# A change to a kernel

A Trainium2 kernel in raw Bass. Each change is traced through the code before it is run; then its result is given, and at the end why.

## The inputs

The reference program's inputs, by name, type and shape:

~~~text
x: float32 [8, 256, 256]
ctx_1024: float32 [8, 256, 256]
L0_attn_Wqkv: float32 [256, 768]
L0_attn_bqkv: float32 [768]
L0_attn_Wout: float32 [256, 256]
L0_attn_bout: float32 [256]
L0_xattn_Wq: float32 [256, 256]
L0_xattn_bq: float32 [256]
L0_xattn_Wk: float32 [256, 256]
L0_xattn_bk: float32 [256]
L0_xattn_Wv: float32 [256, 256]
L0_xattn_bv: float32 [256]
L0_xattn_Wo: float32 [256, 256]
L0_xattn_bo: float32 [256]
L0_ffn_W1: float32 [1024, 256]
L0_ffn_b1: float32 [1024]
L0_ffn_W2: float32 [256, 1024]
L0_ffn_b2: float32 [256]
L1_attn_W_write: float32 [256, 256]
L1_attn_W_read: float32 [256, 256]
L1_attn_decay: float32 [4]
L1_attn_log_alpha: float32 [4]
L1_xattn_W_qa: float32 [8, 256, 256]
L1_xattn_b_qa: float32 [8, 256]
L1_xattn_W_ka: float32 [8, 256, 256]
L1_xattn_b_ka: float32 [8, 256]
L1_xattn_W_va: float32 [8, 256, 256]
L1_xattn_b_va: float32 [8, 256]
L1_xattn_W_qt: float32 [8, 256, 256]
L1_xattn_b_qt: float32 [8, 256]
L1_xattn_W_kt: float32 [8, 256, 256]
L1_xattn_b_kt: float32 [8, 256]
L1_xattn_W_vt: float32 [8, 256, 256]
L1_xattn_b_vt: float32 [8, 256]
L1_xattn_W_o: float32 [8, 256, 256]
L1_xattn_b_o: float32 [8, 256]
L1_xattn_W_ffn: float32 [8, 256, 256]
L1_xattn_b_ffn: float32 [8, 256]
L1_xattn_gamma: float32 [8, 256]
L1_xattn_beta: float32 [8, 256]
L1_xattn_gating_factor: float32 [8]
L1_ffn_Wg: float32 [256, 8]
L1_ffn_bg: float32 [8]
L1_ffn_W1: float32 [8, 256, 1024]
L1_ffn_W2: float32 [8, 1024, 256]
L1_ffn_W3: float32 [8, 256, 1024]
~~~

## The kernel

This version passes the check below. Parts that the changes do not touch are left out, as marked.

~~~python
import numpy as np
import concourse.bass as bass
from concourse import mybir
from concourse.alu_op_type import AluOpType as ALU
from contextlib import ExitStack
F32 = mybir.dt.float32
BF16 = mybir.dt.bfloat16
ACT = mybir.ActivationFunctionType
AX = mybir.AxisListType
P = 128
BATCH = 8
T = 256
D = 256
NT = T // P
NC = D // P
STREAMS = 2
EPS = 1e-5
H0 = 16
DH0 = D // H0
HC = P // DH0
M = 64
LM = T // M
PAIRS = H0 // 2
PINV_ITERS = 6
BR = 3
VW = DH0 + 1
# ... lines 27 to 33 left out
H2 = 8
HD2 = D // H2
VW2 = HD2 + 1
KT2 = 2 * T // P
# ... lines 38 to 48 left out
        tensor, _, emptied, k = self.turn[name]
# ... lines 50 to 53 left out
        tensor, filled, _, k = self.turn[name]
# ... lines 55 to 57 left out
    def await_emptied(self, eng, name):
        _, _, emptied, k = self.turn[name]
        eng.wait_ge(emptied, k)
    def filled(self, name):
        return self.turn[name][1]
    def emptied(self, name):
        return self.turn[name][2]
# ... lines 65 to 106 left out
          (421, 475), (422, 479), (423, PERIOD))
def place(bat, stage):
# ... lines 109 to 121 stand in the diff
    n = int(np.prod(shape))
    n = n if kind == F32 else (n + 1) // 2
    return n + n % 2
def words_before(table, name):
    names = list(table)
    return words_of({n: table[n] for n in names[:names.index(name)]})
def words_of(table):
    return sum(words(kind, shape) for kind, *shape in table.values())
def carve(arena, sizes):
    at, out = 0, {}
    for name, (kind, *shape) in sizes.items():
        n = int(np.prod(shape))
        w = words(kind, shape)
        v = arena[:, at:at + w]
        if kind == BF16:
            v = v.bitcast(BF16)
        v = v[:, 0:n]
        if len(shape) == 2:
            v = v.rearrange("p (a b) -> p a b", a=shape[0])
        if len(shape) == 3:
            v = v.rearrange("p (a b c) -> p a b c", a=shape[0], b=shape[1])
        if len(shape) == 4:
            v = v.rearrange("p (a b c d) -> p a b c d", a=shape[0], b=shape[1], c=shape[2])
        out[name] = v
        at += w
# ... lines 147 to 159 stand in the diff
TERMS = ((HIGH, HIGH), (HIGH, LOW), (LOW, HIGH))
# ... lines 161 to 188 stand in the diff
STACK = 3 * HD2 + 1
MATRICES = {"qkv": 3 * D, "out": D, "dq": D, "dk": D, "dv": D, "do": D, "ff1": FF, "mw": D, "mr": D,
            "qa": D, "ka": D, "va": D, "qt": D, "kt": D, "vt": D,
# ... lines 192 to 195 left out
ROWS = ("v0", "o0", "dv", "do", "ff2", "va", "vt", "go", "gf")
# ... lines 197 to 220 left out
    on = np.stack([np.ones((P, H0)), p[:, None] % 2 == heads // 8, p[:, None] % 4 == heads // 4], 2)
# ... lines 222 to 237 left out
    at = [[0, i, g] for i, g in enumerate(programs)]
    while at:
        at.sort(key=lambda d: (d[0], d[1]))
# ... lines 241 to 246 left out
def layers_kernel(nc, a):
    ctx = ExitStack()
    with ctx:
# ... lines 250 to 252 left out
        def sem(name):
            if name not in sems:
                sems[name] = ctx.enter_context(nc.semaphore(name))
            return sems[name]
# ... lines 257 to 270 left out
        whole_rows, rows = side_by_side("rows", {n: D for n in ROWS})
# ... lines 272 to 293 left out
        st = []
        psum = [ctx.enter_context(nc.psum_tensor(f"bank{i}", [P, 512], F32)) for i in range(8)]
        for s in range(STREAMS):
            arena = arenas[s]
            v = {"x": sb(f"x{s}", [P, NT, D]), "y": sb(f"y{s}", [P, NT, D]), "res": sb(f"res{s}", [P, NT, D]),
                 "xz": sb(f"xz{s}", [P, NC, T + 1]), "ctx": sb(f"ctx{s}", [P, NC, T]),
                 "st": sb(f"st{s}", [P, NT, 6]), "mv": sb(f"mv{s}", [P, NT, 2]),
                 "ve": sb(f"ve{s}", [P, NT]), "rstd": sb(f"rstd{s}", [P, NT])}
            for key, table in (("n", NYSTROM), ("d", DILATED), ("f", FFN), ("r", MEMORY), ("g", GATED)):
# ... lines 303 to 310 stand in the diff
                v[key]["o"], v[key]["oT"] = v[key]["q"], v[key]["k"]
            st.append(v)
        st = [{**st[bat % STREAMS],
               "bk": BankTurns([psum[4 * (bat % STREAMS) + i] for i in range(4)],
                               [sem(f"bank_filled{bat % STREAMS}_{i}") for i in range(4)],
                               [sem(f"bank_emptied{bat % STREAMS}_{i}") for i in range(4)], bank_order(), bat // STREAMS)}
              for bat in range(BATCH)]
# ... lines 318 to 362 left out
                def link(ins):
                    nonlocal n
                    n += 1
                    ins.then_inc(step, 1)
                    dve.wait_ge(step, n)
# ... lines 368 to 416 left out
        def pe_tokens(pe, bat, name, w, col, x, chunks=NC):
            b = st[bat]["bk"].claim(pe, name)
            for t in range(NT):
                for c in range(chunks):
# ... lines 421 to 452 stand in the diff
            yield 0
# ... lines 454 to 461 left out
            pe.wait_ge(sem(f"n_landmarks{s}"), due("n_landmarks", bat, 1))
# ... lines 463 to 467 left out
            pe.wait_ge(sem(f"n_half{s}"), due("n_half", bat, 4))
# ... lines 469 to 483 left out
            pe.wait_ge(sem(f"n_neg{s}"), due("n_neg", bat, 1))
# ... lines 485 to 512 left out
            pe.wait_ge(sem(f"n_a{s}"), due("n_a", bat, 1))
            for g in range(2):
                b = bk.claim(pe, f"n_aT_{g}")
                for p in range(4):
                    for r in HALVES:
# ... lines 518 to 531 stand in the diff
                b = bk.claim(pe, f"{name}_{g}")
# ... lines 533 to 543 left out
            for i in range(PINV_ITERS):
                yield 6 + 2 * i
                end = i == PINV_ITERS - 1
                cols = slice(M, M + DH0) if end else slice(0, M + DH0)
# ... lines 548 to 561 left out
            pe.wait_ge(sem(f"n_answers{s}"), due("n_answers", bat, 1))
# ... lines 563 to 571 stand in the diff
            bk.await_emptied(pe, "n_o1")
# ... lines 573 to 578 left out
        def dve_nystrom(dve, bat, link):
# ... lines 580 to 589 left out
            dve.tensor_reduce(n["qs"][:], n["q"][:].rearrange("p c (m l) -> p c m l", l=LM), axis=AX.X, op=ALU.add)
            bk.await_emptied(dve, "n_k")
            link(dve.tensor_reduce(n["ks"][:], n["k"][:].rearrange("p c (m l) -> p c m l", l=LM), axis=AX.X, op=ALU.add))
            for c in range(NC):
                m = hmask[:, HC:2 * HC, None].to_broadcast([P, HC, M])
                dve.tensor_tensor(n["qlm"][:, c], n["qs"][:, c, None, :].to_broadcast([P, HC, M]), m, ALU.mult)
# ... lines 596 to 603 stand in the diff
            link(dve.tensor_reduce(n["mx2"][:], b3, axis=AX.X, op=ALU.max))
            dve.tensor_tensor(n["a"][:], b3, n["mx2"][:, :, None].to_broadcast([P, PAIRS, M]), ALU.subtract)\
# ... lines 606 to 619 left out
            dve.wait_ge(sem(f"n_zeros{s}"), due("n_zeros", bat, 1))
            dve.tensor_scalar(n["neg"][:, 0:2, 0:H0], n["mx1"][:], -1.0, None, ALU.mult)
            dve.tensor_scalar(n["neg"][:, 2, 0:PAIRS], n["mx3"][:], -1.0, None, ALU.mult).then_inc(sem(f"n_neg{s}"), 1)
            yield 2
            dve.wait_ge(sem(f"n_exp2{s}"), due("n_exp2", bat, 1))
            link(dve.tensor_reduce(n["sum2"][:], n["a"][:], axis=AX.X, op=ALU.add))
# ... lines 626 to 633 stand in the diff
            for u in range(2):
                last = dve.reciprocal(n["ry"][u * M:(u + 1) * M, :], y[u * M:(u + 1) * M, :, u * VW + DH0])
# ... lines 636 to 641 left out
            def part(b, width):
# ... lines 643 to 648 left out
            for i in range(PINV_ITERS):
# ... lines 650 to 655 left out
                    dve.scalar_tensor_tensor(n["wt"][:, q], n["jt"][:, q], -7.0 / CS[i],
                                             eyes[:, None, i * M:(i + 1) * M].to_broadcast([P, 4, M]), ALU.mult, ALU.add)\
# ... lines 658 to 660 left out
                    dve.wait_ge(sem(f"n_shift{s}"), due("n_shift", bat, 2 * i + g + 1))
                    b = bk.await_filled(dve, f"n_qt{i}_{g}")
                    dve.tensor_tensor(n["st"][:, q], part(b, M), n["wt"][:, q], ALU.add)\
                        .then_inc(bk.emptied(f"n_qt{i}_{g}"), 1)
                yield 7 + 2 * i
                for g in range(2):
                    q = slice(4 * g, 4 * g + 4)
                    cols = slice(M, M + DH0) if end else slice(0, M + DH0)
# ... lines 669 to 673 left out
                    dve.scalar_tensor_tensor(n["jz"][:, q, cols], part(b, cols.stop - cols.start), back,
                                             n["jz"][:, q, cols], ALU.mult, ALU.add)\
                        .then_inc(bk.emptied(f"n_rw{i}_{g}"), 1)
            yield 18
            for g in range(2):
                bk.await_emptied(dve, f"n_rw{PINV_ITERS - 1}_{g}")
# ... lines 680 to 690 stand in the diff
                b = bk.await_filled(dve, f"n_o{t}")
                o = b[:, 0:H0 * VW].rearrange("p (h w) -> p h w", w=VW)
                link(dve.reciprocal(n["ro"][:, t, :], o[:, :, DH0]))
# ... lines 694 to 698 left out
        def act_nystrom(act, bat):
# ... lines 700 to 710 left out
            act.copy(n["kb"][:], n["k"][:]).then_inc(sem(f"n_half{s}"), 1)
            act.wait_ge(sem(f"n_landmarks{s}"), due("n_landmarks", bat, 1))
            act.copy(n["klmb"][:], n["klm"][:]).then_inc(sem(f"n_half{s}"), 1)
            act.copy(n["qlmb"][:], n["qlm"][:]).then_inc(sem(f"n_half{s}"), 1)
            yield 1
            bk.await_emptied(act, "n_sim2")
            act.activation(n["a"][:], n["a"][:], ACT.Exp).then_inc(sem(f"n_exp2{s}"), 1)
            yield 2
            b = bk.await_filled(act, "n_negT")
# ... lines 720 to 729 stand in the diff
                act.copy(n["aT"][:, 4 * g:4 * g + 4], b[:, 0:4 * M].rearrange("p (a m) -> p a m", m=M))\
# ... lines 731 to 736 left out
            for i in range(PINV_ITERS):
                yield 6 + 2 * i
                cols = slice(M, M + DH0) if i == PINV_ITERS - 1 else slice(0, M + DH0)
# ... lines 740 to 746 left out
            act.copy(n["oT"][:].rearrange("p c t -> p (c t)"), b[:]).then_inc(bk.emptied("n_oT"), 1)
            yield 28
            act_norm(act, bat, "n_xT")
        def pool_nystrom(pool, bat):
            s, v, bk = bat % STREAMS, st[bat], st[bat]["bk"]
# ... lines 752 to 771 stand in the diff
                               op=ALU.add).then_inc(sem(f"res{s}"), 1)
# ... lines 773 to 798 left out
        def pool_norm(pool, bat, key):
            s, v = bat % STREAMS, st[bat]
            pool.wait_ge(sem(f"variance{key}_{s}"), due("variance", bat, 1))
            pool.tensor_tensor(out=v["rstd"][:], in0=v["ve"][:], in1=NEGH[:], op=ALU.pow)\
                .then_inc(sem(f"rstd{key}_{s}"), 1)
        def pe_norm(pe, bat, key, name):
            s = bat % STREAMS
            pe.wait_ge(sem(f"x{key}_{s}"), due("x", bat, 1))
            pe_transposes(pe, bat, name, st[bat]["x"])
        def act_norm(act, bat, name):
# ... lines 809 to 817 stand in the diff
            yield 100
# ... lines 819 to 826 left out
            for c in range(NC):
                yield 110 + 10 * c
                pe.wait_ge(sem(f"d_keys_half{s}"), due("d_keys_half", bat, 1))
                pe.wait_ge(sem(f"d_queries_high{s}"), due("d_queries_high", bat, 1 + c))
# ... lines 831 to 841 left out
                pe.wait_ge(sem(f"d_neg{s}"), due("d_neg", bat, 1 + c))
# ... lines 843 to 848 left out
                pe.wait_ge(sem(f"d_queries_low{s}"), due("d_queries_low", bat, 1 + c))
                bk.await_emptied(pe, f"d_negT{c}")
                pe.wait_ge(sem(f"d_klow{s}"), due("d_klow", bat, 1))
                for i in range(6):
# ... lines 853 to 860 left out
                    for j in range(heads):
                        pe.matmul(b[:, j * width:(j + 1) * width], sel16[:, c * HC + h + j, :], n["negT"][:, k:NT, :],
                                  start=False, stop=False)
                        last = pe.matmul(b[:, j * width:j * width + P], identb[:], consts["below"][:], start=False,
# ... lines 865 to 882 stand in the diff
            pe_transposes(pe, bat, "d_oT", n["o"])
# ... lines 884 to 888 left out
        def dve_dilated(dve, bat, link):
# ... lines 890 to 893 left out
            for m in range(NC):
                last = dve.tensor_scalar(n["q"][:, m, :], b[:, m * T:(m + 1) * T], bias["dq"][:, m:m + 1],
                                         float(DH0) ** -0.5, ALU.add, ALU.mult)
# ... lines 897 to 904 stand in the diff
                    bk.await_done(dve, f"d_s{c - 1}_5")
                else:
                    bk.await_emptied(dve, "d_q")
                    link(dve.tensor_copy(n["qh"], n["q"][:]))
                dve.tensor_tensor(n["qmb"][:], n["qh"][:, c, None, :].to_broadcast([P, HC, T]),
                                  hmask[:, 0:HC, None].to_broadcast([P, HC, T]), ALU.mult)\
                    .then_inc(sem(f"d_queries_high{s}"), 1)
                if c == 0:
                    dve.tensor_tensor(n["ql"], n["q"][:], n["qh"], ALU.subtract).then_inc(sem(f"d_low{s}"), 1)
                    dve.wait_ge(sem(f"d_keys_half{s}"), due("d_keys_half", bat, 1))
                    dve.tensor_tensor(n["kl"], n["k"][:], n["kb"][:], ALU.subtract).then_inc(sem(f"d_klow{s}"), 1)
# ... lines 916 to 924 left out
                dve.wait_ge(sem(f"d_v{s}"), due("d_v", bat, 1))
                if c:
# ... lines 927 to 935 stand in the diff
                    bk.await_emptied(dve, f"d_o{c}_{t}")
            dve.tensor_scalar(n["s"][:].rearrange("p t h b -> p (t h b)"),
                              n["n"][:].rearrange("p t h b w -> p (t h b) w")[:, :, DH0], TINY, None, ALU.max)\
                .then_inc(sem(f"d_sum{s}"), 1)
            valid = consts["valid"][:].rearrange("p (h b) -> p h b", b=BR)[:, None].to_broadcast([P, NT, H0, BR])
# ... lines 941 to 945 left out
            dve.wait_ge(sem(f"d_sum{s}"), due("d_sum", bat, 1))
            dve.reciprocal(n["rc"][:], n["s"][:])
            dve.wait_ge(sem(f"d_sum{s}"), due("d_sum", bat, 2))
# ... lines 949 to 970 left out
        def act_dilated(act, bat):
# ... lines 972 to 976 left out
                last = act.activation(n["k"][:, m, :], b[:, m * T:(m + 1) * T], ACT.Identity, bias=bias["dk"][:, m:m + 1])
# ... lines 978 to 987 stand in the diff
                act.copy(n["negT"][:].rearrange("p a b -> p (a b)"), b[:, 0:P].bitcast(BF16))\
                    .then_inc(bk.emptied(f"d_negT{c}"), 1)
# ... lines 990 to 998 stand in the diff
                    b = bk.await_filled(act, f"d_o{c}_{t}")
                    act.copy(n["n"][:, t, c * HC:(c + 1) * HC].rearrange("p h b w -> p (h b w)"), b[:, 0:HC * BR * VW])\
                        .then_inc(bk.emptied(f"d_o{c}_{t}"), 1)
            yield 130
            act.wait_ge(sem(f"d_sum{s}"), due("d_sum", bat, 1))
            act.activation(n["ls"][:], n["s"][:], ACT.Ln).then_inc(sem(f"d_sum{s}"), 1)
# ... lines 1005 to 1009 left out
        def pool_dilated(pool, bat):
# ... lines 1011 to 1014 left out
            pool.tensor_tensor(out=v["res"][:], in0=v["x"][:], in1=rows["do"][:, None, :].to_broadcast([P, NT, D]),
# ... lines 1016 to 1028 stand in the diff
                    bk.await_done(pool, f"d_s{c - 1}_5")
                pool.wait_ge(sem(f"d_low{s}"), due("d_low", bat, 1))
                pool.tensor_tensor(out=n["qml"][:], in0=n["ql"][:, c, None, :].to_broadcast([P, HC, T]),
                                   in1=hmask[:, 0:HC, None].to_broadcast([P, HC, T]), op=ALU.mult)\
# ... lines 1033 to 1043 stand in the diff
        def pe_ffn(pe, bat):
            s, v, bk = bat % STREAMS, st[bat], st[bat]["bk"]
# ... lines 1046 to 1129 left out
        def dve_memory(dve, bat, link):
# ... lines 1131 to 1133 left out
            for i in range(4):
                b = bk.await_filled(dve, f"r_s{i}")
                out, table, t = (n["s0"], dec0, T) if i < 2 else (n["s1"], dec1, P)
# ... lines 1137 to 1150 left out
        def pe_gated(pe, bat):
# ... lines 1152 to 1163 left out
            pe.wait_ge(sem(f"g_high{s}"), due("g_high", bat, len(ROPES)))
# ... lines 1165 to 1174 left out
            pe.wait_ge(sem(f"g_neg{s}"), due("g_neg", bat, 1))
            b = bk.claim(pe, "g_negT")
            bb = b[:, 0:P].bitcast(BF16)
            for t in range(NT):
                last = pe.transpose(bb[0:H2, t * P:(t + 1) * P], n["neg"][:, t, :], identb[:])
# ... lines 1180 to 1191 stand in the diff
                    last.then_inc(sem(f"g_weights_used{s}"), 1)
            for h in range(H2):
# ... lines 1194 to 1200 stand in the diff
                    for j in range(NT):
                        last = pe.matmul(b[:, j * T:(j + 1) * T], n["stack"][0:STACK, i, h, j * P:(j + 1) * P],
                                         n["stack"][0:STACK, 2 + i, h, :], start=True, stop=True)
                    last.then_inc(bk.filled(f"g_s{h}_{i}"), 1)
# ... lines 1205 to 1221 left out
        def dve_gated(dve, bat, link):
# ... lines 1223 to 1225 left out
            for i, (key, _, _, sin) in enumerate(ROPES):
                yield 400 + i / 6
                bk.await_emptied(dve, "g_" + key)
# ... lines 1229 to 1232 left out
                dve.wait_ge(sem(f"g_cos{s}"), due("g_cos", bat, i + 1))
                dve.tensor_tensor(n["sum"][:, i % 2], n["sum"][:, i % 2], rot, ALU.add).then_inc(sem(f"g_sum{s}"), 1)
# ... lines 1235 to 1242 stand in the diff
                    yield 401 + (2 * h + t) / 16
# ... lines 1244 to 1247 left out
            for h in (H2 - 2, H2 - 1):
# ... lines 1249 to 1264 stand in the diff
                o = b[:, 0:H2 * VW2].rearrange("p (h w) -> p h w", w=VW2)
                link(dve.reciprocal(n["ro"][:, t, :], o[:, :, HD2]))
# ... lines 1267 to 1283 left out
        def act_gated(act, bat):
# ... lines 1285 to 1287 left out
            def high(i):
                act.wait_ge(sem(f"g_sum{s}"), due("g_sum", bat, i + 1))
                act.copy(n["hl"][:, HIGH, i], n["sum"][:, i % 2].rearrange("p c t -> p (c t)"))\
                    .then_inc(sem(f"g_high{s}"), 1)
            for i, (key, _, _, _) in enumerate(ROPES):
                yield 400 + i / 6
                b = bk.await_filled(act, "g_" + key)
                if i >= 2:
                    act.wait_ge(sem(f"g_sum{s}"), due("g_sum", bat, i - 1))
# ... lines 1297 to 1299 left out
                last.then_inc(bk.emptied("g_" + key), 1)
                if i:
# ... lines 1302 to 1330 stand in the diff
            yield 421
# ... lines 1332 to 1336 left out
        def pool_gated(pool, bat):
# ... lines 1338 to 1344 left out
                pool.wait_ge(sem(f"g_high{s}"), due("g_high", bat, i + 1))
                pool.tensor_tensor(out=n["hl"][:, LOW, i], in0=n["sum"][:, i % 2].rearrange("p c t -> p (c t)"),
                                   in1=n["hl"][:, HIGH, i], op=ALU.subtract).then_inc(sem(f"g_low{s}"), 1)
            for i, (key, _, cos, _) in enumerate(ROPES):
                yield 400 + i / 6
                bk.await_emptied(pool, "g_" + key)
                if i >= 2:
                    pool.wait_ge(sem(f"g_low{s}"), due("g_low", bat, i - 1))
                pool.tensor_tensor(out=n["sum"][:, i % 2], in0=n["feat"][:, i % 2],
                                   in1=tables[cos][:, None, :].to_broadcast([P, NC, T]), op=ALU.mult)\
                    .then_inc(sem(f"g_cos{s}"), 1)
                if i:
                    low(i - 1)
# ... lines 1358 to 1375 stand in the diff
            pool_norm(pool, bat, "5")
# ... lines 1377 to 1396 left out
                sp.wait_ge(sem(f"g_low{s}"), due("g_low", bat, i + 2))
# ... lines 1398 to 1431 left out
        def sp_weights(sp):
            for j in range(len(pieces) + 2):
                yield spread[min(j, len(pieces) - 1)]
                if j < len(pieces):
                    which, name, c, cols = pieces[j]
# ... lines 1437 to 1440 left out
                if j >= 2:
                    which, name, c, cols = pieces[j - 2]
# ... lines 1443 to 1489 left out
                def link(ins):
                    nonlocal links
                    links += 1
                    ins.then_inc(dve_link, 1)
                    dve.wait_ge(dve_link, links)
# ... lines 1495 to 1535 left out
def experts_kernel(nc, a):
    ctx = ExitStack()
    with ctx:
        def sb(name, shape, dt=F32):
            return ctx.enter_context(nc.sbuf_tensor(name, shape, dt))
        def sem(name):
            return ctx.enter_context(nc.semaphore(name))
# ... lines 1543 to 1603 left out
        FE = HF // P
# ... lines 1605 to 1639 left out
                def link(ins):
                    nonlocal n
                    n += 1
                    ins.then_inc(step, 1)
                    dve.wait_ge(step, n)
# ... lines 1645 to 1714 left out
        with nc.Block() as block:
# ... lines 1716 to 1725 left out
            def _(sp):
                def rows(i, u):
# ... lines 1728 to 1731 left out
                def weights(dst, src, e, u, loaded):
# ... lines 1733 to 1755 left out
            def _(pe):
# ... lines 1757 to 1764 left out
                def hidden(i, u):
                    pe.wait_ge(te[u], i + 2)
                    pe.wait_ge(wl[u], i * 64 + 64)
                    for f in range(FE):
                        b = f % 4
                        pe.wait_ge(hr[b], i * 4 + 2 * u + f // 4 + 1)
                        for col, w in ((0, w1[u]), (SLOTS, w3[u])):
                            terms = [(c, *term) for c in range(NC) for term in TERMS]
# ... lines 1773 to 1776 left out
                def answer(i, u):
# ... lines 1778 to 1781 left out
                    for t in range(ST):
                        terms = [(f, *term) for f in range(FE) for term in TERMS]
# ... lines 1784 to 1799 left out
            def _(act):
# ... lines 1801 to 1803 left out
                def high(i, u, f):
# ... lines 1805 to 1894 left out
                def link(ins):
                    nonlocal n
                    n += 1
                    ins.then_inc(summed, 1)
                    dve.wait_ge(summed, n)
# ... lines 1900 to 1926 left out
def lay_out(i):
    f = lambda n: np.asarray(i[n])
    e = 3
    cols = lambda b: np.ascontiguousarray(b.reshape(-1, P).T)
# ... lines 1931 to 1984 left out
~~~

## The check

Each version is built for the chip and then run in the instruction-level simulator with its race detector on. The run must end, and the outputs must be finite and agree with the reference within bounds. A version can fail by a data race, a semaphore race, a deadlock, NaN or inf, wrong values, a read of memory that it has not written, or a refusal by the build. The simulator fills memory that was never written with NaN and refuses most reads of bytes that still belong to an earlier tile.

## Change 1, to the kernel above

~~~diff
--- before.py
+++ after.py
@@ -109,13 +109,11 @@
     within = float(np.interp(stage, [s for s, _ in PLACES], [p for _, p in PLACES]))
     return (bat // STREAMS) * PERIOD + within
 PER_BATCH = {"input_turned": 16, "input": 16, "context": 16, "stored": 16, "res": 5, "variance": 1, "rstd": 1, "x": 1,
-             "n_landmarks": 1, "n_half": 4, "n_neg": 1, "n_values": 2, "n_weights_high": 8,
-             "n_weights_split": 8, "n_shift": 2 * PINV_ITERS, "n_zeros": 1, "n_exp2": 1, "n_a": 1, "n_answers": 1,
+             "n_landmarks": 1, "n_half": 4, "n_neg": 1, "n_shift": 2 * PINV_ITERS, "n_zeros": 1, "n_exp2": 1, "n_a": 1, "n_answers": 1,
              "n_vones": 1, "n_gz": 1,
-             "d_keys_half": 1, "d_queries_high": 2, "d_neg": 2, "d_queries_low": 2, "d_klow": 1, "d_values": 3,
-             "d_weights_high": 12, "d_weights_split": 12, "d_o": 1, "d_low": 1, "d_v": 1, "d_sum": 2,
-             "g_high": 4, "g_neg": 1, "g_split": 8, "g_weights_used": 6, "g_stacked": 16 * 27, "g_values": 2,
-             "g_cos": 4, "g_sum": 4, "g_low": 4, "g_high_second": 8, "g_high_first": 8}
+             "d_keys_half": 1, "d_queries_high": 2, "d_neg": 2, "d_queries_low": 2, "d_klow": 1, "d_values": 2, "d_o": 1, "d_low": 1, "d_v": 1, "d_sum": 2,
+             "g_high": 4, "g_neg": 1, "g_weights_used": 6, "g_stacked": 16 * 27, "g_ones": 1,
+             "g_cos": 4, "g_sum": 4, "g_low": 4}
 def due(name, bat, count):
     return bat // STREAMS * PER_BATCH[name] + count
 def words(kind, shape):
@@ -147,13 +145,12 @@
     return out, at
 NYSTROM = {
     "q": (F32, NC, T), "k": (F32, NC, T), "qb": (BF16, NC, T), "kb": (BF16, NC, T),
-    "v": (BF16, 2 * NT, H0, VW), "qs": (F32, NC, M), "ks": (F32, NC, M), "kl": (F32, NC, M),
+    "v": (F32, NT, H0, VW), "qs": (F32, NC, M), "ks": (F32, NC, M), "kl": (F32, NC, M),
     "qlm": (F32, NC, HC, M), "klm": (F32, NC, HC, M), "qlmb": (BF16, NC, HC, M), "klmb": (BF16, NC, HC, M),
     "mx1": (F32, NT, H0), "mx3": (F32, PAIRS), "mx2": (F32, PAIRS), "sum2": (F32, PAIRS), "rs2": (F32, PAIRS),
     "neg": (BF16, 3, P), "negT": (BF16, 3, P),
-    "a": (F32, PAIRS, M), "ry": (F32, PAIRS), "z2": (F32, PAIRS, DH0), "g": (BF16, 2, PAIRS, 2 * VW),
-    "ro": (F32, NT, H0), "e": (F32, 2, 2 * T),
-    "e1": (BF16, 2, PAIRS, T), "e3": (BF16, 2 * NT, NC, HC * M),
+    "a": (F32, PAIRS, M), "ry": (F32, PAIRS), "g": (F32, PAIRS, 2 * VW),
+    "ro": (F32, NT, H0), "e1": (F32, PAIRS, T), "e3": (F32, NT, NC, HC * M),
 }
 HIGH, LOW = 0, 1
 HALVES = (slice(0, M), slice(M, P))
@@ -161,28 +158,28 @@
 SQUARE, WIDE = (F32, PAIRS, M), (F32, PAIRS, M + DH0)
 PINV = {
     "q": {"qw": WIDE, "st": SQUARE}, "qlm": {"jz": WIDE}, "klm": {"aT": SQUARE, "jt": SQUARE}, "qlmb": {"az": WIDE},
-    "e3": {"wt": SQUARE}, "e": {"v32": (F32, NT, D)},
+    "e3": {"wt": SQUARE},
 }
 CS = [3.25 ** i for i in range(PINV_ITERS + 1)]
 DILATED = {
-    "q": (F32, NC, T), "k": (F32, NC, T), "kb": (BF16, NC, T), "v": (BF16, 2 * NT, H0, BR * VW),
-    "kl": (BF16, NC, T), "ql": (BF16, NC, T), "qh": (BF16, NC, T), "qml": (BF16, HC, T), "qmb": (BF16, HC, T), "p0": (BF16, 2, HC, T), "p1": (BF16, 2, HC, P), "e": (F32, 2, 2 * T),
+    "q": (F32, NC, T), "k": (F32, NC, T), "kb": (BF16, NC, T), "v": (F32, NT, H0, BR * VW),
+    "kl": (BF16, NC, T), "ql": (BF16, NC, T), "qh": (BF16, NC, T), "qml": (BF16, HC, T), "qmb": (BF16, HC, T),
+    "p0": (F32, HC, T), "p1": (F32, HC, P),
     "mx": (F32, NT, H0), "neg": (BF16, NT, P), "negT": (BF16, NT, P),
     "s": (F32, NT, H0, BR), "ls": (F32, NT, H0, BR), "isz": (F32, NT, H0, BR), "w": (F32, NT, H0, BR),
     "rc": (F32, NT, H0, BR), "lm": (F32, NT, H0), "rz": (F32, NT, H0),
     "n": (F32, NT, H0, BR, VW),
 }
-DILATED_UNDER = {"e": {"v32": (F32, NT, D)}}
 FFN = {"h": (F32, FC, T)}
 MEMORY = {"v": (F32, NT, D), "s0": (F32, H1, T), "s1": (F32, H1, P), "r": (F32, NC, T)}
 GATED = {
     "hl": (BF16, 2, 4, NC * T), "rot": (F32, 2, NC, T),
     "stack": (BF16, 4, H2, T),
-    "p": (BF16, 4, KT2, T), "e": (F32, 2, 2, T), "v": (BF16, 2, KT2, H2, VW2),
+    "p": (F32, 2, KT2, T), "v": (F32, KT2, H2, VW2),
     "mx": (F32, NT, H2), "neg": (BF16, NT, H2), "negT": (BF16, NT, P), "ro": (F32, NT, H2),
 }
 GATED_UNDER = {
-    "p": {"feat": (F32, 2, NC, T), "sum": (F32, 2, NC, T)}, "e": {"v32": (F32, KT2, D)},
+    "p": {"feat": (F32, 2, NC, T), "sum": (F32, 2, NC, T)},
     "hl": {"o": (F32, NT, D), "oT": (F32, NC, T), "u": (F32, NT, D), "n": (F32, NT, D)},
     "rot": {"nT": (F32, NC, T), "f": (F32, NT, D)},
 }
@@ -303,8 +300,6 @@
                 v[key], _ = carve(arena[:], table)
             for under, table in PINV.items():
                 v["n"].update(carve(arena[:, words_before(NYSTROM, under):], table)[0])
-            for under, table in DILATED_UNDER.items():
-                v["d"].update(carve(arena[:, words_before(DILATED, under):], table)[0])
             for under, table in GATED_UNDER.items():
                 v["g"].update(carve(arena[:, words_before(GATED, under):], table)[0])
             for key in "nd":
@@ -421,32 +416,16 @@
                     last = pe.matmul(b[:, t * D:(t + 1) * D], x[:, c, t * P:(t + 1) * P], w[:, c, col:col + D],
                                      start=c == 0, stop=c == chunks - 1)
             last.then_inc(st[bat]["bk"].filled(name), 1)
-        def act_weights_high(act, bat, key, names, highs, stage, before=0):
-            s, bk, e = bat % STREAMS, st[bat]["bk"], st[bat][key]["e"]
-            high, split = sem(f"{key}_weights_high{s}"), sem(f"{key}_weights_split{s}")
-            def make_high(i):
-                bk.await_emptied(act, names[i])
-                act.copy(highs[i], e[:, i % 2]).then_inc(high, 1)
+        def act_exponentials(act, bat, names, weights, stage):
+            bk = st[bat]["bk"]
             for i, name in enumerate(names):
                 yield stage + i / len(names)
                 b = bk.await_filled(act, name)
-                if before + i >= 2:
-                    act.wait_ge(split, due(f"{key}_weights_split", bat, before + i - 1))
-                act.activation(e[:, i % 2], b[:], ACT.Exp).then_inc(bk.emptied(name), 1)
-                if i:
-                    make_high(i - 1)
-            yield stage + 1
-            make_high(len(names) - 1)
-        def dve_weights_low(dve, bat, key, highs, lows, stage, before=0):
-            s, e = bat % STREAMS, st[bat][key]["e"]
-            for i in range(len(highs)):
-                yield stage + (i + 1) / len(highs)
-                dve.wait_ge(sem(f"{key}_weights_high{s}"), due(f"{key}_weights_high", bat, before + i + 1))
-                dve.tensor_tensor(lows[i], e[:, i % 2], highs[i], ALU.subtract)\
-                    .then_inc(sem(f"{key}_weights_split{s}"), 1)
-        def nystrom_weights(n, part):
-            return [n["e1"][:, part, 2 * i:2 * i + 2, :].rearrange("p a t -> p (a t)") for i in range(4)] + \
-                   [n["e3"][:, part * NT + t, c, :] for t in range(NT) for c in range(NC)]
+                act.activation(weights[i], b[:], ACT.Exp).then_inc(bk.emptied(name), 1)
+        NYSTROM_SCORES = [f"n_s1_{i}" for i in range(4)] + [f"n_s3_{t}{c}" for t in range(NT) for c in range(NC)]
+        def nystrom_weights(n):
+            return [n["e1"][:, 2 * i:2 * i + 2, :].rearrange("p a t -> p (a t)") for i in range(4)] + \
+                   [n["e3"][:, t, c, :] for t in range(NT) for c in range(NC)]
         def pe_nystrom(pe, bat):
             s, v, bk = bat % STREAMS, st[bat], st[bat]["bk"]
             n, x = v["n"], x_of(bat)
@@ -518,14 +497,15 @@
                         last = pe.matmul(b[r, p * M:(p + 1) * M], n["az"][r, 4 * g + p, 0:M], ident[r, r], start=True, stop=True)
                 last.then_inc(bk.filled(f"n_aT_{g}"), 1)
             b = bk.claim(pe, "n_y")
-            pe.wait_ge(sem(f"n_values{s}"), due("n_values", bat, 2))
-            pe.wait_ge(sem(f"n_weights_split{s}"), due("n_weights_split", bat, 8))
+            pe.wait_ge(sem(f"n_vones{s}"), due("n_vones", bat, 1))
+            bk.await_emptied(pe, "n_v")
+            for name in NYSTROM_SCORES:
+                bk.await_emptied(pe, name)
             for p in range(PAIRS):
-                terms = [(t, *term) for t in range(NT) for term in TERMS]
-                for j, (t, w, x) in enumerate(terms):
+                for t in range(NT):
                     last = pe.matmul(b[:, p * 2 * VW:(p + 1) * 2 * VW],
-                                     n["e3"][:, w * NT + t, p // 4, (p % 4) * P:(p % 4 + 1) * P],
-                                     n["v"][:, x * NT + t, 2 * p:2 * p + 2, :], start=j == 0, stop=j == len(terms) - 1)
+                                     n["e3"][:, t, p // 4, (p % 4) * P:(p % 4 + 1) * P],
+                                     n["v"][:, t, 2 * p:2 * p + 2, :], start=t == 0, stop=t == NT - 1)
             last.then_inc(bk.filled("n_y"), 1)
             yield 5
             def products(name, g, lhs, rhs, width):
@@ -563,9 +543,8 @@
             for t in range(NT):
                 b = bk.claim(pe, f"n_o{t}")
                 for p in range(PAIRS):
-                    for j, (w, x) in enumerate(TERMS):
-                        last = pe.matmul(b[:, p * 2 * VW:(p + 1) * 2 * VW], n["e1"][:, w, p, t * P:(t + 1) * P],
-                                         n["g"][:, x, p, :], start=j == 0, stop=j == len(TERMS) - 1)
+                    last = pe.matmul(b[:, p * 2 * VW:(p + 1) * 2 * VW], n["e1"][:, p, t * P:(t + 1) * P],
+                                     n["g"][:, p, :], start=True, stop=True)
                 last.then_inc(bk.filled(f"n_o{t}"), 1)
             yield 26
             bk.await_emptied(pe, "n_o0")
@@ -596,8 +575,9 @@
                 dve.tensor_tensor(n["klm"][:, c], n["ks"][:, c, None, :].to_broadcast([P, HC, M]), m, ALU.mult)
             dve.tensor_scalar(n["kl"][:], n["ks"][:], 1.0 / LM, None, ALU.mult).then_inc(sem(f"n_landmarks{s}"), 1)
             b = bk.await_filled(dve, "n_v")
-            dve.tensor_tensor(n["v32"], b[:].rearrange("p (t d) -> p t d", t=NT),
-                              rows["v0"][:, None, :].to_broadcast([P, NT, D]), ALU.add).then_inc(bk.emptied("n_v"), 1)
+            dve.tensor_tensor(n["v"][:, :, :, 0:DH0], b[:].rearrange("p (t h d) -> p t h d", t=NT, h=H0),
+                              rows["v0"].rearrange("p (h d) -> p h d", h=H0)[:, None].to_broadcast([P, NT, H0, DH0]),
+                              ALU.add).then_inc(bk.emptied("n_v"), 1)
             yield 1
             b = bk.await_filled(dve, "n_sim2")
             b3 = b[:].rearrange("p (a m) -> p a m", m=M)
@@ -626,8 +606,6 @@
             link(dve.reciprocal(n["rs2"][:], n["sum2"][:]))
             dve.tensor_tensor(n["az"][:, :, 0:M], n["a"][:], n["rs2"][:, :, None].to_broadcast([P, PAIRS, M]), ALU.mult)\
                 .then_inc(sem(f"n_a{s}"), 1)
-            yield 3
-            yield from dve_weights_low(dve, bat, "n", nystrom_weights(n, HIGH), nystrom_weights(n, LOW), 3)
             yield 4
             b = bk.await_filled(dve, "n_y")
             y = b[:, 0:PAIRS * 2 * VW].rearrange("p (a w) -> p a w", w=2 * VW)
@@ -680,11 +658,7 @@
             dve.wait_ge(sem(f"n_vones{s}"), due("n_vones", bat, 1))
             own = [(r, slice(u * VW, u * VW + DH0)) for u, r in enumerate(HALVES)]
             for r, cols in own:
-                last = dve.tensor_scalar(n["g"][r, HIGH, :, cols], n["jz"][r, :, M:M + DH0], CS[PINV_ITERS], None, ALU.mult)
-            link(last)
-            for r, cols in own:
-                last = dve.scalar_tensor_tensor(n["g"][r, LOW, :, cols], n["jz"][r, :, M:M + DH0], CS[PINV_ITERS],
-                                                n["g"][r, HIGH, :, cols], ALU.mult, ALU.subtract)
+                last = dve.tensor_scalar(n["g"][r, :, cols], n["jz"][r, :, M:M + DH0], CS[PINV_ITERS], None, ALU.mult)
             last.then_inc(sem(f"n_answers{s}"), 1)
             yield 25
             for t in range(NT):
@@ -720,10 +694,7 @@
             act.copy(n["negT"][:].rearrange("p a b -> p (a b)"), b[:, 0:3 * P // 2].bitcast(BF16))\
                 .then_inc(bk.emptied("n_negT"), 1)
             yield 3
-            act.wait_ge(sem(f"n_values{s}"), due("n_values", bat, 2))
-            yield from act_weights_high(act, bat, "n", [f"n_s1_{i}" for i in range(4)] +
-                                        [f"n_s3_{t}{c}" for t in range(NT) for c in range(NC)],
-                                        nystrom_weights(n, HIGH), 3)
+            yield from act_exponentials(act, bat, NYSTROM_SCORES, nystrom_weights(n), 3)
             yield 4
             for g in range(2):
                 b = bk.await_filled(act, f"n_aT_{g}")
@@ -752,20 +723,11 @@
             n = v["n"]
             yield 0
             pool.memset(n["neg"][:], 0.0).then_inc(sem(f"n_zeros{s}"), 1)
-            pool.memset(n["v"][:, 0:NT, :, DH0], 1.0)
-            pool.memset(n["v"][:, NT:2 * NT, :, DH0], 0.0)
+            pool.memset(n["v"][:, :, :, DH0], 1.0)
             pool.memset(n["g"][:], 0.0).then_inc(sem(f"n_gz{s}"), 1)
             pool.wait_ge(sem(f"n_gz{s}"), due("n_gz", bat, 1))
-            pool.memset(n["g"][0:M, HIGH, :, DH0], 1.0)
-            pool.memset(n["g"][M:P, HIGH, :, VW + DH0], 1.0).then_inc(sem(f"n_vones{s}"), 1)
-            pool.wait_ge(sem(f"n_vones{s}"), due("n_vones", bat, 1))
-            yield 0.6
-            bk.await_emptied(pool, "n_v")
-            v32 = n["v32"].rearrange("p t (h d) -> p t h d", h=H0)
-            pool.tensor_copy(n["v"][:, 0:NT, :, 0:DH0], v32).then_inc(sem(f"n_values{s}"), 1)
-            pool.wait_ge(sem(f"n_values{s}"), due("n_values", bat, 1))
-            pool.tensor_tensor(out=n["v"][:, NT:2 * NT, :, 0:DH0], in0=v32, in1=n["v"][:, 0:NT, :, 0:DH0],
-                               op=ALU.subtract).then_inc(sem(f"n_values{s}"), 1)
+            pool.memset(n["g"][0:M, :, DH0], 1.0)
+            pool.memset(n["g"][M:P, :, VW + DH0], 1.0).then_inc(sem(f"n_vones{s}"), 1)
             yield 18
             pool.wait_ge(sem(f"input{s}"), due("input", bat, 16))
             pool.tensor_tensor(out=v["res"][:], in0=v["x"][:], in1=rows["o0"][:, None, :].to_broadcast([P, NT, D]),
@@ -809,9 +771,9 @@
             s, v, bk = bat % STREAMS, st[bat], st[bat]["bk"]
             b = bk.await_filled(act, name)
             act.copy(x_of(bat), b[:].rearrange("p (c t) -> p c t", c=NC)).then_inc(bk.emptied(name), 1)
-        def dilated_weights(n, part):
-            return [n["p0"][:, part, 2 * i:2 * i + 2, :].rearrange("p h t -> p (h t)") for i in range(4)] + \
-                   [n["p1"][:, part, 4 * i:4 * i + 4, :].rearrange("p h t -> p (h t)") for i in range(2)]
+        def dilated_weights(n):
+            return [n["p0"][:, 2 * i:2 * i + 2, :].rearrange("p h t -> p (h t)") for i in range(4)] + \
+                   [n["p1"][:, 4 * i:4 * i + 4, :].rearrange("p h t -> p (h t)") for i in range(2)]
         def pe_dilated(pe, bat):
             s, v, bk = bat % STREAMS, st[bat], st[bat]["bk"]
             n, x = v["d"], x_of(bat)
@@ -865,18 +827,17 @@
                                          stop=j == heads - 1)
                     last.then_inc(bk.filled(f"d_s{c}_{i}"), 1)
                 yield 113 + 10 * c
-                pe.wait_ge(sem(f"d_values{s}"), due("d_values", bat, 3))
-                pe.wait_ge(sem(f"d_weights_split{s}"), due("d_weights_split", bat, 6 * (c + 1)))
+                pe.wait_ge(sem(f"d_values{s}"), due("d_values", bat, 2))
+                for i in range(6):
+                    bk.await_emptied(pe, f"d_s{c}_{i}")
                 for t in range(NT):
                     yield 113 + 10 * c + t / 4
                     b = bk.claim(pe, f"d_o{c}_{t}")
                     for h in range(HC):
                         out = b[:, h * BR * VW:(h + 1) * BR * VW]
-                        terms = [(k, *term) for k in range(t + 1) for term in TERMS]
-                        for j, (k, w, x) in enumerate(terms):
-                            weights = n["p1"][:, w, h, :] if k else n["p0"][:, w, h, t * P:(t + 1) * P]
-                            last = pe.matmul(out, weights, n["v"][:, x * NT + k, c * HC + h, :],
-                                             start=j == 0, stop=j == len(terms) - 1)
+                        for k in range(t + 1):
+                            weights = n["p1"][:, h, :] if k else n["p0"][:, h, t * P:(t + 1) * P]
+                            last = pe.matmul(out, weights, n["v"][:, k, c * HC + h, :], start=k == 0, stop=k == t)
                     last.then_inc(bk.filled(f"d_o{c}_{t}"), 1)
             yield 131
             pe.wait_ge(sem(f"d_o{s}"), due("d_o", bat, 1))
@@ -897,8 +858,9 @@
             last.then_inc(bk.emptied("d_q"), 1)
             yield 106
             b = bk.await_filled(dve, "d_v")
-            dve.tensor_tensor(n["v32"], b[:].rearrange("p (t d) -> p t d", t=NT),
-                              rows["dv"][:, None, :].to_broadcast([P, NT, D]), ALU.add).then_inc(bk.emptied("d_v"), 1)
+            dve.tensor_tensor(n["v"][:, :, :, 0:DH0], b[:].rearrange("p (t h d) -> p t h d", t=NT, h=H0),
+                              rows["dv"].rearrange("p (h d) -> p h d", h=H0)[:, None].to_broadcast([P, NT, H0, DH0]),
+                              ALU.add).then_inc(bk.emptied("d_v"), 1)
             for c in range(NC):
                 yield 110 + 10 * c
                 if c:
@@ -927,9 +889,6 @@
                     bk.await_done(dve, f"d_negT{c - 1}")
                 dve.tensor_scalar(n["neg"][:, :, c * HC:(c + 1) * HC], n["mx"][:, :, c * HC:(c + 1) * HC], -1.0, None,
                                   ALU.mult).then_inc(sem(f"d_neg{s}"), 1)
-                yield 112 + 10 * c
-                yield from dve_weights_low(dve, bat, "d", dilated_weights(n, HIGH), dilated_weights(n, LOW),
-                                           112 + 10 * c, 6 * c)
             yield 130
             for c in range(NC):
                 for t in range(NT):
@@ -978,10 +937,6 @@
             last.then_inc(bk.emptied("d_k"), 1)
             bk.await_emptied(act, "d_k")
             act.copy(n["kb"][:], n["k"][:]).then_inc(sem(f"d_keys_half{s}"), 1)
-            yield 106
-            bk.await_emptied(act, "d_v")
-            act.copy(n["v"].rearrange("p t h (b w) -> p t h b w", b=BR)[:, 0:NT, :, 0, 0:DH0],
-                     n["v32"].rearrange("p t (h d) -> p t h d", h=H0)).then_inc(sem(f"d_values{s}"), 1)
             for c in range(NC):
                 yield 111 + 10 * c
                 b = bk.await_filled(act, f"d_negT{c}")
@@ -990,9 +945,7 @@
                 yield 112 + 10 * c
                 if c:
                     bk.await_done(act, f"d_o{c - 1}_1")
-                act.wait_ge(sem(f"d_values{s}"), due("d_values", bat, 2))
-                yield from act_weights_high(act, bat, "d", [f"d_s{c}_{i}" for i in range(6)], dilated_weights(n, HIGH),
-                                            112 + 10 * c, 6 * c)
+                yield from act_exponentials(act, bat, [f"d_s{c}_{i}" for i in range(6)], dilated_weights(n), 112 + 10 * c)
                 yield 113 + 10 * c
                 for t in range(NT):
                     yield 113 + 10 * c + t / 4
@@ -1016,13 +969,7 @@
                                op=ALU.add).then_inc(sem(f"res{s}"), 1)
             pool.memset(n["neg"][:], 0.0).then_inc(sem(f"d_v{s}"), 1)
             v4 = n["v"].rearrange("p t h (b w) -> p t h b w", b=BR)
-            v32 = n["v32"].rearrange("p t (h d) -> p t h d", h=H0)
-            pool.memset(v4[:, 0:NT, :, 0, DH0], 1.0)
-            pool.memset(v4[:, NT:2 * NT, :, 0, DH0], 0.0)
-            yield 106
-            pool.wait_ge(sem(f"d_values{s}"), due("d_values", bat, 1))
-            pool.tensor_tensor(out=v4[:, NT:2 * NT, :, 0, 0:DH0], in0=v32, in1=v4[:, 0:NT, :, 0, 0:DH0],
-                               op=ALU.subtract).then_inc(sem(f"d_values{s}"), 1)
+            pool.memset(v4[:, :, :, 0, DH0], 1.0).then_inc(sem(f"d_values{s}"), 1)
             for c in range(NC):
                 yield 110 + 10 * c
                 if c:
@@ -1033,11 +980,12 @@
                     .then_inc(sem(f"d_queries_low{s}"), 1)
                 if c == 0:
                     yield 111
-                    pool.wait_ge(sem(f"d_values{s}"), due("d_values", bat, 2))
+                    pool.wait_ge(sem(f"d_values{s}"), due("d_values", bat, 1))
+                    bk.await_emptied(pool, "d_v")
                     valid = consts["valid"][:].rearrange("p (h b) -> p h b", b=BR)
                     for br in range(1, BR):
                         last = pool.tensor_tensor(out=v4[:, :, :, br, :], in0=v4[:, :, :, 0, :],
-                                                  in1=valid[:, None, :, br, None].to_broadcast([P, 2 * NT, H0, VW]), op=ALU.mult)
+                                                  in1=valid[:, None, :, br, None].to_broadcast([P, NT, H0, VW]), op=ALU.mult)
                     last.then_inc(sem(f"d_values{s}"), 1)
             yield 132
             pool_norm(pool, bat, "1")
@@ -1180,12 +1128,11 @@
             last.then_inc(bk.filled("g_negT"), 1)
             def values(h):
                 for i in range(2):
-                    pe.wait_ge(sem(f"g_split{i}_{s}"), due("g_split", bat, h + 1))
+                    bk.await_emptied(pe, f"g_s{h}_{i}")
                 for t in range(NT):
-                    terms = [(k, w, x) for k in range(KT2) for w, x in ((HIGH, HIGH), (HIGH, LOW), (LOW, HIGH))]
-                    for j, (k, w, x) in enumerate(terms):
-                        last = pe.matmul(o[t][:, h * VW2:(h + 1) * VW2], n["p"][:, 2 * (h % 2) + w, k, t * P:(t + 1) * P],
-                                         n["v"][:, x, k, h, :], start=j == 0, stop=j == len(terms) - 1)
+                    for k in range(KT2):
+                        last = pe.matmul(o[t][:, h * VW2:(h + 1) * VW2], n["p"][:, h % 2, k, t * P:(t + 1) * P],
+                                         n["v"][:, k, h, :], start=k == 0, stop=k == KT2 - 1)
                     if h == H2 - 1:
                         last.then_inc(bk.filled(f"g_o{t}"), 1)
                 if h < H2 - 2:
@@ -1194,7 +1141,9 @@
                 yield 410 + h
                 if h == 0:
                     pe.wait_ge(sem(f"g_stacked{s}"), due("g_stacked", bat, 16 * STACKED))
-                    pe.wait_ge(sem(f"g_values{s}"), due("g_values", bat, 2))
+                    pe.wait_ge(sem(f"g_ones{s}"), due("g_ones", bat, 1))
+                    for key in ("va", "vt"):
+                        bk.await_emptied(pe, "g_" + key)
                     o = [bk.claim(pe, f"g_o{t}") for t in range(NT)]
                 for i in range(2):
                     b = bk.claim(pe, f"g_s{h}_{i}")
@@ -1235,8 +1184,9 @@
             for i, k in enumerate(("va", "vt")):
                 yield 400 + (4 + i) / 6
                 b = bk.await_filled(dve, "g_" + k)
-                dve.tensor_tensor(n["v32"][:, 2 * i:2 * i + 2, :], b[:].rearrange("p (t d) -> p t d", t=NT),
-                                  rows[k][:, None, :].to_broadcast([P, NT, D]), ALU.add).then_inc(bk.emptied("g_" + k), 1)
+                dve.tensor_tensor(n["v"][:, 2 * i:2 * i + 2, :, 0:HD2], b[:].rearrange("p (t h d) -> p t h d", t=NT, h=H2),
+                                  rows[k].rearrange("p (h d) -> p h d", h=H2)[:, None].to_broadcast([P, NT, H2, HD2]),
+                                  ALU.add).then_inc(bk.emptied("g_" + k), 1)
             yield 401
             for h in range(H2):
                 for t in range(NT):
@@ -1249,16 +1199,6 @@
                 for t in range(NT):
                     bk.await_emptied(dve, f"g_m{h}_{t}")
             dve.tensor_scalar(n["neg"][:], n["mx"][:], -1.0, None, ALU.mult).then_inc(sem(f"g_neg{s}"), 1)
-            for h in range(H2):
-                yield 410 + h
-                w = n["p"][:, 2 * (h % 2):2 * (h % 2) + 2]
-                bk.await_emptied(dve, f"g_s{h}_1")
-                if h >= 2:
-                    dve.wait_ge(sem(f"g_weights_used{s}"), due("g_weights_used", bat, h - 1))
-                dve.tensor_copy(w[:, HIGH, 2:4, :], n["e"][:, 1]).then_inc(sem(f"g_high_second{s}"), 1)
-                dve.wait_ge(sem(f"g_high_second{s}"), due("g_high_second", bat, h + 1))
-                dve.tensor_tensor(w[:, LOW, 2:4, :], n["e"][:, 1], w[:, HIGH, 2:4, :], ALU.subtract)\
-                    .then_inc(sem(f"g_split1_{s}"), 1)
             yield 418
             for t in range(NT):
                 b = bk.await_filled(dve, f"g_o{t}")
@@ -1302,29 +1242,18 @@
                     high(i - 1)
             yield 400 + 4 / 6
             high(len(ROPES) - 1)
-            yield 401
-            bk.await_emptied(act, "g_va")
-            bk.await_emptied(act, "g_vt")
-            act.copy(n["v"][:, HIGH, :, :, 0:HD2], n["v32"].rearrange("p k (h d) -> p k h d", h=H2))\
-                .then_inc(sem(f"g_values{s}"), 1)
             yield 402
             b = bk.await_filled(act, "g_negT")
             act.copy(n["negT"][0:H2].rearrange("p a b -> p (a b)"), b[0:H2, 0:P].bitcast(BF16))\
                 .then_inc(bk.emptied("g_negT"), 1)
             for h in range(H2):
                 yield 410 + h
-                if h == 0:
-                    act.wait_ge(sem(f"g_values{s}"), due("g_values", bat, 2))
+                if h >= 2:
+                    act.wait_ge(sem(f"g_weights_used{s}"), due("g_weights_used", bat, h - 1))
                 for i in range(2):
                     b = bk.await_filled(act, f"g_s{h}_{i}")
-                    if h:
-                        act.wait_ge(sem(f"g_split{i}_{s}"), due("g_split", bat, h))
-                    act.activation(n["e"][:, i], b[:].rearrange("p (k t) -> p k t", t=T), ACT.Exp)\
+                    act.activation(n["p"][:, h % 2, 2 * i:2 * i + 2, :], b[:].rearrange("p (k t) -> p k t", t=T), ACT.Exp)\
                         .then_inc(bk.emptied(f"g_s{h}_{i}"), 1)
-                bk.await_emptied(act, f"g_s{h}_0")
-                if h >= 2:
-                    act.wait_ge(sem(f"g_weights_used{s}"), due("g_weights_used", bat, h - 1))
-                act.copy(n["p"][:, 2 * (h % 2) + HIGH, 0:2, :], n["e"][:, 0]).then_inc(sem(f"g_high_first{s}"), 1)
             yield 419
             b = bk.await_filled(act, "g_oT")
             act.copy(n["oT"][:].rearrange("p c t -> p (c t)"), b[:]).then_inc(bk.emptied("g_oT"), 1)
@@ -1358,18 +1287,7 @@
             yield 400 + 4 / 6
             low(len(ROPES) - 1)
             yield 401
-            v32 = n["v32"].rearrange("p k (h d) -> p k h d", h=H2)
-            pool.memset(n["v"][:, HIGH, :, :, HD2], 1.0)
-            pool.memset(n["v"][:, LOW, :, :, HD2], 0.0)
-            pool.wait_ge(sem(f"g_values{s}"), due("g_values", bat, 1))
-            pool.tensor_tensor(out=n["v"][:, LOW, :, :, 0:HD2], in0=v32, in1=n["v"][:, HIGH, :, :, 0:HD2],
-                               op=ALU.subtract).then_inc(sem(f"g_values{s}"), 1)
-            for h in range(H2):
-                yield 410 + h
-                w = n["p"][:, 2 * (h % 2):2 * (h % 2) + 2]
-                pool.wait_ge(sem(f"g_high_first{s}"), due("g_high_first", bat, h + 1))
-                pool.tensor_tensor(out=w[:, LOW, 0:2, :], in0=n["e"][:, 0], in1=w[:, HIGH, 0:2, :], op=ALU.subtract)\
-                    .then_inc(sem(f"g_split0_{s}"), 1)
+            pool.memset(n["v"][:, :, :, HD2], 1.0).then_inc(sem(f"g_ones{s}"), 1)
             yield 420
             pool_norm(pool, bat, "4")
             yield 422
~~~

### Trace

1. Hunks in order.
- `PER_BATCH`: drops the split counters; `d_values` 3→2; adds `g_ones` 1.
- `NYSTROM`: `v`, `g`, `e1`, `e3` become F32; `z2` and `e` go.
- `PINV`, `DILATED`, `GATED`: `v32` and `e` go; `v`, `p0`, `p1`, `p` become F32.
- The carve of `DILATED_UNDER` goes.
- `act_exponentials` replaces the two split helpers.
- PE `n_y`, `n_o{t}`: fp32 matmuls; `n_y` gets new waits.
- DVE writes `v` and `g` directly.
- ACT and Pool Nystrom lose `n_values`.
- Dilated PE, DVE, ACT, Pool: same scheme on `d_values`, `d_v`, `d_s{c}_{i}`.
- Gated PE, DVE, ACT, Pool: `g_ones`, `g_va`, `g_vt`, `g_s{h}_{i}`, `g_weights_used`.

2. Arena words.
- Nystrom `v` stays 544 at 1536. `g` stays 272 and moves 6632→6504. `e1` lies at 6808..8856 and `e3` at 8856..10904 (old end 12056).
- Dilated `v` stays 1632, `p0` 2048, `p1` 1024. `mx` moves to 8800 and `neg` to 8832; the end is 11264.
- Gated `p` stays 2048 at 7168. `v` (1056) moves to 9216..10272.
All three tables shrink. `wt` (512) still fits under `e3`; `feat` + `sum` = 2048 still fill `p`. No printed line names `z2`, `e` or `v32` any more.

3. Meaning of `await_emptied`. It is `eng.wait_ge(emptied, k)`. ACT calls `bk.await_emptied(act, "d_k")` straight after its own increment of that semaphore and then reads `k`, so the value `k` marks this turn's evacuation. Each score bank gets one increment, attached to the Exp, and each value bank one, attached to the DVE add. The Trainium skill, "PSUM — Partial Sum Buffer", states that an increment attached to an engine instruction fires on its completion, so these waits also cover the SBUF writes.

4. Nystrom `v`. Does PE read unwritten or racing bytes?
- DVE writes `n["v"][:, :, :, 0:DH0]`, shape [128,2,16,16]. Both inputs have that shape, and only one is in PSUM.
- Pool writes column 16. The words are disjoint: 17h+16 against 17h..17h+15.
- PE waits `await_emptied(pe, "n_v")` for the first.
- For the second, PE waits `n_vones` ≥ 1 (2 for bat 2, 4 for bat 6). The increment sits on the second `g` memset, which Pool issues after the `v` memset and after its `n_gz` wait.
The Trainium skill, "TensorE: Matmul & The Clock Gate", calls GPSIMD strict FIFO per Q7 core. The `n_gz` memset spans all 128 partitions, so every core has passed the `v` memset. The warning about cross-core reads does not apply, since no Pool instruction reads here. All 17 columns are written before the read.

5. Nystrom weights. `weights[0..3]` are `e1[:, 2i:2i+2]` (512 words) and `weights[4..7]` are `e3[:, t, c]` (512 words), in the order of `NYSTROM_SCORES`. PE waits for all eight.
- `n_y`: p=0 fills columns 0..34 and p=7 fills 238..272; t=0 starts, t=1 stops.
- Each group ends before the next start clears the bank's bits, so no partial sum is lost.
- `n_o{t}` comes later in the PE stream than those waits and also waits `n_answers`.
- `wt` overwrites `e3` on DVE only after `bk.await_filled(dve, "n_y")`.
The dropped ACT wait on `n_values` protected `v32` under `e`, and both names are gone.

6. Nystrom `g`. It is zeroed, then the ones follow `n_gz`. DVE waits `n_vones`, writes `g[0:64, :, 0:16]` and `g[64:128, :, 17:33]`, and increments `n_answers` on the last write of its FIFO queue. The removed `link` served only the removed LOW term. The indices now match the shape (8, 34).

7. Dilated `v`. DVE writes columns 0:16 of 51, which is branch 0 of `(b w)`. Pool writes column 16 and takes `d_values` to 1. Pool then waits `d_values` ≥ 1 and `await_emptied(pool, "d_v")`, writes branches 1 and 2, and takes it to 2. PE waits for 2. That is two increments a batch, matching the table: bat 2 waits 3 and 4, bat 6 waits 7 and 8. One engine makes both increments, with a wait between them. PE's ordering after the DVE write passes through Pool's wait.

8. Dilated weights. For c=0 the four `p0` and two `p1` slices are each 512 words, and PE awaits all six turns. For c=1, could Exp overwrite `p0` under the c=0 matmuls? `bk.await_done(act, f"d_o{c - 1}_1")` precedes it; the body of `await_done` is left out. Output columns run h·51, ending at 408 ≤ 512. t=0 uses k=0 alone; t=1 uses `p0[:, h, 128:256]` with `v[:, 0]` and then `p1` with `v[:, 1]`. The removed DVE block carried only high-part waits; the c=1 writes of `qmb` and `neg` keep their own `await_done` lines.

9. Gated `p` over `feat` and `sum`. `p[:, 0]` is `feat` and `p[:, 1]` is `sum`. ACT lost its `g_values` wait, so is the last reader of `sum` finished?
- That reader is Pool's `low(3)`. The ones memset follows it on Pool over all partitions and increments `g_ones`.
- PE waits `g_ones` at h=0, before any score matmul, and ACT's Exp waits for the score bank to be filled.
- DVE's rope work precedes `g_sum`, which `high(i)` waits for earlier in ACT's own queue.
The chain Pool → PE → ACT orders the overwrite.

10. Gated slot reuse. `values(h)` increments `g_weights_used` for h = 0..5, six in all. ACT waits 1 at h=2 (`values(0)` read slot 0), 3 at h=4, and 6 at h=7 (`values(5)` read slot 1). The wait now stands before both Exps. `values(h)` waits for both banks `g_s{h}_0` and `g_s{h}_1`, which cover k 0:2 and 2:4. The call site of `values` is left out. ACT at h needs only `values(h-2)`, which needs only ACT at h-2, so the printed waits form no cycle.

11. Gated `v`. `va` fills k 0:2 and `vt` fills k 2:4, columns 0:32; Pool fills column 32. PE waits for all three at h=0. Output columns end at 8·33 = 264.

12. Stages across the two streams. The new waits point to earlier stages: Pool 111 on DVE 106, PE 113+10c on Pool 111 and ACT below 113+10c, PE 410 on Pool 401 and DVE below 401. The `n_y` wait stands where the old split wait stood and now needs only ACT's stage 3. No removed counter is named in a printed wait.

13. Operands. Both matmul operands are now F32 in SBUF, with fp32 output in PSUM. The Trainium skill, "TensorE: Matmul & The Clock Gate", allows a moving operand up to 128×512 for all dtypes; 34, 51 and 33 columns lie within that. Pool touches SBUF only. One fp32 product computes what the three bf16 terms approximated, and also includes the low×low part they dropped. The cross-layer waits around the moved offsets are left out.

14. Weighing. No printed line gives a race, a miscount or an unwritten read. The riskiest new access is the gated Exp writing `p[:, 1]` over `sum`; `pe.wait_ge(sem(f"g_ones{s}"), due("g_ones", bat, 1))` closes it. The remaining risk lies in unseen lines. The version is expected to pass.

Verdict before the run: it passes the check (chance of passing: 80 in 100).

### Result

The version failed with a data race.

~~~text
RaceCondition: Serialization hazard (Pool instruction with Q7 core 0 writing SBUF partitions 64-79 then Pool instruction with Q7 core 4 writing SBUF partitions 64-79): the earlier instruction is Pool instruction #14 and engine Pool is only synchronized with Pool instructions through #12 when the current instruction issues; two Q7 cores both reading, or both writing, the same 16 SBUF partitions at the same time can corrupt data and hang the Pool engine (seen on trn2 hardware). Make the Pool engine wait for the earlier instruction's completion before it issues the current one.
Earlier instruction:
I-16850 :  PL Memset out=[dt.float32@arena0_set+727433:[[11264, 64], [34, 8]]] mode=Const constant=1065353216  update:S[n_vones0]++1
Current instruction:
I-16851 :  PL Memset out=[dt.bfloat16@arena1_set+11200:[[22528, 128], [1, 384]]] mode=Const constant=0  update:S[n_zeros1]++1
~~~

## Trying a fix

The message pairs two Pool writes. Instruction #14, the earlier, is the ones memset `n["g"][M:P, :, VW + DH0]`; it starts at partition 64, so Q7 core 0 writes partitions 64-79. The current one is the next stream's `n["neg"]` memset (`n_zeros1`) over 128 partitions, where core 4 writes 64-79. Pool's last wait is on `n_gz`, incremented by the whole `g` memset, #12; #13 is the lower-half ones memset. Nothing waits for #14. The change set this off by deleting, with the split, Pool's wait on `n_vones`. Step 4 weighed only cross-core reads. A repair must hold Pool until #14 completes, before any next Pool instruction. Restoring that wait directly after #14 covers every follower, in either stream. No other printed Pool operand starts off partition 0.

~~~diff
--- before.py
+++ after.py
@@ -729,4 +729,5 @@
             pool.memset(n["g"][0:M, :, DH0], 1.0)
             pool.memset(n["g"][M:P, :, VW + DH0], 1.0).then_inc(sem(f"n_vones{s}"), 1)
+            pool.wait_ge(sem(f"n_vones{s}"), due("n_vones", bat, 1))
             yield 18
             pool.wait_ge(sem(f"input{s}"), due("input", bat, 16))
~~~

Pool cannot issue the next memset until #14 has incremented `n_vones`, so core 4 no longer meets core 0 on partitions 64-79. The count is one per batch, as `PER_BATCH` has it, and the wait follows its own increment with no yield between, so it brings no deadlock and no space. What remains is a second fault that the early stop hid, in the new waits of the dilated or gated layers or in the moved offsets; none shows in the printed lines. Chance of passing: 88 in 100.

The patched version passed the check.

The run confirms that the one restored wait is enough for the check and that the check finds no second fault behind the first; the patched version was not run on a chip. The patch cures the fault. It gives up only the overlap of the upper-half ones memset with Pool's next instruction, and the whole fp32 change stays. The printed code shows no other place to mend. The try's "Nothing waits for #14" holds for Pool alone: PE and DVE wait for it through `n_vones`. Its "before any next Pool instruction" asks more than the message's rule, which needs the hold only before a Pool instruction that has other cores write partitions 64-127.

## Why change 1 failed

The deciding rule comes from the message: two Q7 cores must not both write, or both read, the same 16 partitions at once, here even in different arenas. In the passing kernel, Pool's own wait on `n_vones` stood before the `yield` at which Pool may turn to the other stream. The increment fires when the memset completes, so the wait removes the overlap.

Consecutive Pool instructions are no barrier between cores. The message reports corruption and hangs on trn2; this kernel was not run on a chip.

The trace in hindsight. No step listed the waits that left with Pool's Nystrom block. Step 1 says only "ACT and Pool Nystrom lose `n_values`", yet that hunk also removes Pool's own wait on `n_vones`. Steps 4 and 6 treated `n_vones` only as a signal to PE and DVE.

Step 4's order of the `v` memset before the `n_gz` memset holds, since both start at partition 0 and put the same core on the same partitions. Its remark on cross-core reads is also right for reads, but it left out two writes that put different cores on the same partitions. The memset that step 4 calls the second `g` memset is the third in the code, the upper-half ones memset; the order drawn from it still holds.

The printed code showed a Pool wait on Pool's own semaphore directly after a memset that starts at partition 64, and a `yield` at which Pool may turn to the other stream's 128-partition memset. No step looked at that next Pool instruction. Step 14's "No printed line gives a race" is therefore false, and so is its "The remaining risk lies in unseen lines": the deleted wait and both memsets are printed. The patched version passed with that wait alone put back.

To carry over. When a block is removed from a Pool program, list every wait in it, including Pool's waits on its own semaphores. Where two Pool instructions both write, or both read, the same 16 partitions but start at different partitions, as `[M:P]` and a whole tile do, different cores may serve them: check that Pool waits for the earlier one's completion before it issues the later one, which may belong to the other stream and another buffer.
